# Query/key bias add moved to the Scalar engine, with the rotary products reworked on the Vector engine and their semaphores recounted

A Trainium2 kernel in raw Bass, reviewed for correctness before it was run.

## The reference

~~~python
import numpy as np
import jax
import jax.numpy as jnp
def _softmax(x, axis=-1):
    return jax.nn.softmax(x, axis=axis)
def _gelu(x):
    return jax.nn.gelu(x, approximate=True)
def _silu(x):
    return jax.nn.silu(x)
def _sigmoid(x):
    return jax.nn.sigmoid(x)
def _layernorm(x, axis=-1, eps=1e-05):
    m = jnp.mean(x, axis=axis, keepdims=True)
    v = jnp.var(x, axis=axis, keepdims=True)
    return (x - m) / jnp.sqrt(v + eps)
def _scatter_add(tgt, idx, src, axis=0):
    return tgt.at[idx].add(src)
def _segment_sum(src, seg, n):
    return jax.ops.segment_sum(src, seg, n)
kernel_name = 'mk_flamingo_gated_d1_seqx_r4_896e5e'
def setup_inputs(seed: int=0):
    np.random.seed(seed)
    _w = jnp.asarray
    def _rec_inputs():
        import jax
        import jax.numpy as jnp
        _rk = jax.random.key(seed)
        x = -0.0002928 + 1 * jax.random.normal(jax.random.fold_in(_rk, 1), (32, 256, 256), jnp.float32)
        _lenS = 256 - jax.random.randint(jax.random.fold_in(_rk, 7), (32,), 0, max(1, 256 // 4) + 1, jnp.int32)
        _lenS2 = 256 - jax.random.randint(jax.random.fold_in(_rk, 8), (32,), 0, max(1, 256 // 4) + 1, jnp.int32)
        _ctx_1024P = jax.random.normal(jax.random.fold_in(_rk, 11), (32, 16, 256), jnp.float32)
        _ctx_1024c = jax.random.dirichlet(jax.random.fold_in(_rk, 511), 0.3 * jnp.ones((16,), jnp.float32), (32, 256))
        _ctx_1024t = jnp.einsum('bsk,bkd->bsd', _ctx_1024c, _ctx_1024P)
        _ctx_1024t = _ctx_1024t * jax.lax.rsqrt(jnp.mean(jnp.square(_ctx_1024t)) + 1e-12) * 0.953939
        ctx_1024 = -1.39393e-06 + 0.999914 * (_ctx_1024t + 0.3 * jax.random.normal(jax.random.fold_in(_rk, 611), (32, 256, 256), jnp.float32))
        _g = jax.random.normal(jax.random.fold_in(_rk, 9001), (2, 1), jnp.float32)
        _g = jnp.sign(_g) * jnp.maximum(jnp.abs(_g), 1.0) + (_g == 0) * 1.0
        g_xattn = _g[0]
        g_ffn = _g[1]
        return (x, ctx_1024, g_xattn, g_ffn)
    x, ctx_1024, g_xattn, g_ffn = _rec_inputs()
    def _L0_xattn_setup():
        import jax, jax.numpy as jnp
        import numpy as np
        H = 16
        D_MODEL = 256
        D_K = D_MODEL // H
        WINDOW = 50
        ROPE_BASE = 10000.0
        def _rope_tables(seq_len, dim, dtype):
            inv_freq = 1.0 / ROPE_BASE ** (jnp.arange(0, dim, 2, dtype=jnp.float32) / dim)
            t = jnp.arange(seq_len, dtype=jnp.float32)
            freqs = t[:, None] * inv_freq[None, :]
            emb = jnp.concatenate([freqs, freqs], axis=-1)
            return (jnp.cos(emb).astype(dtype), jnp.sin(emb).astype(dtype))
        def _rotate_half(x):
            d = x.shape[-1] // 2
            return jnp.concatenate([-x[..., d:], x[..., :d]], axis=-1)
        key = jax.random.key(seed)
        ks = jax.random.split(key, 11)
        B, S = (2, 512)
        scale = 1.0 / np.sqrt(D_MODEL)
        inp = {'query': jax.random.normal(ks[0], (B, S, D_MODEL), jnp.float32), 'key': jax.random.normal(ks[1], (B, S, D_MODEL), jnp.float32), 'value': jax.random.normal(ks[2], (B, S, D_MODEL), jnp.float32), 'Wq': jax.random.normal(ks[3], (D_MODEL, D_MODEL), jnp.float32) * scale, 'bq': jnp.zeros((D_MODEL,), jnp.float32), 'Wk': jax.random.normal(ks[4], (D_MODEL, D_MODEL), jnp.float32) * scale, 'bk': jnp.zeros((D_MODEL,), jnp.float32), 'Wv': jax.random.normal(ks[5], (D_MODEL, D_MODEL), jnp.float32) * scale, 'bv': jnp.zeros((D_MODEL,), jnp.float32), 'Wo': jax.random.normal(ks[6], (D_MODEL, D_MODEL), jnp.float32) * scale, 'bo': jnp.zeros((D_MODEL,), jnp.float32)}
        return inp
    _L0_xattn_all = _L0_xattn_setup()
    _L0_xattn_in = {k: v for k, v in _L0_xattn_all.items() if k in ('Wq', 'bq', 'Wk', 'bk', 'Wv', 'bv', 'Wo', 'bo')}
    del _L0_xattn_all
    def _L0_ffn_setup():
        import jax, jax.numpy as jnp
        import numpy as np
        BLOCK = 32
        W_BITS = 4
        ACT_BITS = 16
        def act_qdq(x):
            qmax = 2.0 ** (ACT_BITS - 1) - 1.0
            scale = jnp.maximum(jnp.max(jnp.abs(x)) / qmax, 1e-12)
            return jnp.clip(jnp.round(x / scale), -qmax - 1.0, qmax) * scale
        def fixed_qdq_u16(x):
            scale = 1.0 / 65536.0
            return jnp.clip(jnp.round(x / scale), 0.0, 65535.0) * scale
        def lpbq_dequant(w):
            O, I = w.shape
            qmax = 2.0 ** (W_BITS - 1) - 1.0
            wb = w.reshape(O, I // BLOCK, BLOCK)
            s = jnp.maximum(jnp.max(jnp.abs(wb), axis=-1, keepdims=True) / qmax, 1e-12)
            wq = jnp.clip(jnp.round(wb / s), -qmax - 1.0, qmax) * s
            return wq.reshape(O, I)
        key = jax.random.key(seed)
        k1, k2, k3, k4 = jax.random.split(key, 4)
        B, S, H, I = (2, 1024, 256, 768)
        x = jax.random.normal(k1, (B, S, H), jnp.float32)
        w_gate = jax.random.normal(k2, (I, H), jnp.float32) * 0.02
        w_up = jax.random.normal(k3, (I, H), jnp.float32) * 0.02
        w_down = jax.random.normal(k4, (H, I), jnp.float32) * 0.02
        return {'x': x, 'w_gate': w_gate, 'w_up': w_up, 'w_down': w_down}
    _L0_ffn_all = _L0_ffn_setup()
    _L0_ffn_in = {k: v for k, v in _L0_ffn_all.items() if k in ('w_gate', 'w_up', 'w_down')}
    del _L0_ffn_all
    return {'x': x, 'ctx_1024': ctx_1024, 'g_xattn': g_xattn, 'g_ffn': g_ffn, 'L0_xattn_Wq': _L0_xattn_in['Wq'], 'L0_xattn_bq': _L0_xattn_in['bq'], 'L0_xattn_Wk': _L0_xattn_in['Wk'], 'L0_xattn_bk': _L0_xattn_in['bk'], 'L0_xattn_Wv': _L0_xattn_in['Wv'], 'L0_xattn_bv': _L0_xattn_in['bv'], 'L0_xattn_Wo': _L0_xattn_in['Wo'], 'L0_xattn_bo': _L0_xattn_in['bo'], 'L0_ffn_w_gate': _L0_ffn_in['w_gate'], 'L0_ffn_w_up': _L0_ffn_in['w_up'], 'L0_ffn_w_down': _L0_ffn_in['w_down']}
def reference(x, ctx_1024, g_xattn, g_ffn, L0_xattn_Wq, L0_xattn_bq, L0_xattn_Wk, L0_xattn_bk, L0_xattn_Wv, L0_xattn_bv, L0_xattn_Wo, L0_xattn_bo, L0_ffn_w_gate, L0_ffn_w_up, L0_ffn_w_down):
    import jax
    import jax.numpy as jnp
    def _L0_xattn_ref(query, key, value, Wq, bq, Wk, bk, Wv, bv, Wo, bo):
        import jax, jax.numpy as jnp
        import numpy as np
        H = 16
        D_MODEL = 256
        D_K = D_MODEL // H
        WINDOW = 50
        ROPE_BASE = 10000.0
        def _rope_tables(seq_len, dim, dtype):
            inv_freq = 1.0 / ROPE_BASE ** (jnp.arange(0, dim, 2, dtype=jnp.float32) / dim)
            t = jnp.arange(seq_len, dtype=jnp.float32)
            freqs = t[:, None] * inv_freq[None, :]
            emb = jnp.concatenate([freqs, freqs], axis=-1)
            return (jnp.cos(emb).astype(dtype), jnp.sin(emb).astype(dtype))
        def _rotate_half(x):
            d = x.shape[-1] // 2
            return jnp.concatenate([-x[..., d:], x[..., :d]], axis=-1)
        B, S, _ = query.shape
        def proj(x, W, b):
            return (x @ W.T + b).reshape(B, S, H, D_K).transpose(0, 2, 1, 3)
        q = proj(query, Wq, bq)
        k = proj(key, Wk, bk)
        v = proj(value, Wv, bv)
        cos, sin = _rope_tables(S, D_K, q.dtype)
        q = q * cos + _rotate_half(q) * sin
        k = k * cos + _rotate_half(k) * sin
        scores = jnp.einsum('bhqd,bhkd->bhqk', q, k) / np.sqrt(D_K)
        idx = jnp.arange(S)
        dist = jnp.abs(idx[None, :] - idx[:, None])
        scores = jnp.where(dist <= WINDOW, scores, jnp.asarray(-1000000000.0, scores.dtype))
        p = jax.nn.softmax(scores, axis=-1)
        out = jnp.einsum('bhqk,bhkd->bhqd', p, v)
        out = out.transpose(0, 2, 1, 3).reshape(B, S, D_MODEL)
        return out @ Wo.T + bo
    def _L0_ffn_ref(x, w_gate, w_up, w_down):
        import jax, jax.numpy as jnp
        import numpy as np
        BLOCK = 32
        W_BITS = 4
        ACT_BITS = 16
        def act_qdq(x):
            qmax = 2.0 ** (ACT_BITS - 1) - 1.0
            scale = jnp.maximum(jnp.max(jnp.abs(x)) / qmax, 1e-12)
            return jnp.clip(jnp.round(x / scale), -qmax - 1.0, qmax) * scale
        def fixed_qdq_u16(x):
            scale = 1.0 / 65536.0
            return jnp.clip(jnp.round(x / scale), 0.0, 65535.0) * scale
        def lpbq_dequant(w):
            O, I = w.shape
            qmax = 2.0 ** (W_BITS - 1) - 1.0
            wb = w.reshape(O, I // BLOCK, BLOCK)
            s = jnp.maximum(jnp.max(jnp.abs(wb), axis=-1, keepdims=True) / qmax, 1e-12)
            wq = jnp.clip(jnp.round(wb / s), -qmax - 1.0, qmax) * s
            return wq.reshape(O, I)
        x = act_qdq(x)
        up = act_qdq(x @ lpbq_dequant(w_up).T)
        gate = act_qdq(x @ lpbq_dequant(w_gate).T)
        sig = fixed_qdq_u16(jax.nn.sigmoid(gate))
        gate = act_qdq(gate * sig)
        o = act_qdq(gate * up)
        return o @ lpbq_dequant(w_down).T
    x = x + jnp.tanh(g_xattn[0]) * _L0_xattn_ref(_layernorm(x, axis=-1), ctx_1024, ctx_1024, L0_xattn_Wq, L0_xattn_bq, L0_xattn_Wk, L0_xattn_bk, L0_xattn_Wv, L0_xattn_bv, L0_xattn_Wo, L0_xattn_bo)
    x = x + jnp.tanh(g_ffn[0]) * _L0_ffn_ref(_layernorm(x, axis=-1), L0_ffn_w_gate, L0_ffn_w_up, L0_ffn_w_down)
    return x
_drawn_inputs = setup_inputs
def setup_inputs(seed=0):
    import zlib
    import numpy as np
    out = dict(_drawn_inputs(seed))
    spreads = {'L0_xattn_bq': (0.0, 0.498),
     'L0_xattn_bk': (0.0, 0.8),
     'L0_xattn_bv': (0.0, 0.1),
     'L0_xattn_bo': (0.0, 0.1)}
    factors = {}
    for name, (base, spread) in spreads.items():
        noise = np.random.default_rng([zlib.crc32(name.encode()), seed]).standard_normal(out[name].shape)
        drawn = base * np.exp(spread * noise) if base else spread * noise
        out[name] = jnp.asarray(drawn.astype(out[name].dtype))
    for name, factor in factors.items():
        out[name] = (out[name] * factor).astype(out[name].dtype)
    return out
~~~

## The kernel before

This version passed the check below.

Parts that the change does not touch are left out, as marked.

~~~python
from contextlib import ExitStack
import numpy as np
import concourse.bass as bass
from concourse import mybir
F32 = mybir.dt.float32
BF16 = mybir.dt.bfloat16
F16 = mybir.dt.float16
I16 = mybir.dt.int16
U16 = mybir.dt.uint16
ALU = mybir.AluOpType
ACT = mybir.ActivationFunctionType
X = mybir.AxisListType.X
XY = mybir.AxisListType.XY
RMAX = bass.bass_isa.ReduceOp.max
P = 128
B, S, D = 32, 256, 256
H, DK = 16, 16
HALF = DK // 2
I = 768
WINDOW = 50
BLOCK, WQMAX = 32, 7.0
AQMAX = 32767.0
EPS_LN, EPS_Q = 1e-5, 1e-12
WTOP = 2048.0
PRODUCTS = ((0, 0), (0, 1), (1, 0))
T = S // P
C = D // P
SPAN = P + WINDOW
FAR = S - SPAN
PAIRS = H // 2
SLOTS = PAIRS
NBUF = 3
HALVES = 2
STACK_Q = (0, 0, 0, 1, 1, 2)
STACK_K = (0, 1, 2, 0, 1, 0)
STACK = len(STACK_Q) * DK
SHIFT = 2
OUT = 2 * DK
TILE = 512
RING = 6
LATE = 4
class Batch:
    def __init__(self, rnd, unit, late):
# ... lines 44 to 46 left out
        self.real = 0 <= self.n < B
    def before(self, k):
        return Batch(self.rnd, self.buf, k)
def ring_tile(probs, b, pair, c):
# ... lines 51 to 58 left out
def prepare(nc, dram, w, banks, keep):
    with ExitStack() as ctx:
        def sb(name, shape, dt=F32):
            return ctx.enter_context(nc.sbuf_tensor(name, shape, dt))
        def sem(name):
            return ctx.enter_context(nc.semaphore(name))
# ... lines 65 to 97 left out
        def _(sp):
            sp.dma_start(keep["ident"][:], dram["ident"]).then_inc(ident_in, 16)
            for n in ffn[:1] + attn + ffn[1:]:
# ... lines 101 to 103 left out
                if n == ffn[0]:
# ... lines 105 to 110 left out
                    sp.dma_start(grow[:, 1:2], w["g_ffn"].rearrange("(a n) -> a n", a=1)).then_inc(bias_in, 16)
            sp.dma_start(keep["cos"][:], dram["cos"]).then_inc(consts_in, 16)
            sp.dma_start(keep["sin"][:], dram["sin"]).then_inc(consts_in, 16)
            sp.dma_start(keep["band"][:], dram["band"]).then_inc(consts_in, 16)
            sp.wait_ge(part_step, 5)
            for k in range(3):
                for t in range(T):
                    sp.dma_start(keep["bias"][k:k + 1, t * D:(t + 1) * D], bpart[:, k, :]).then_inc(bias_rows, 16)
            sp.wait_ge(bias_rows, 96)
            sp.wait_ge(consts_in, 48)
# ... lines 121 to 131 left out
        def _(dve):
# ... lines 133 to 140 left out
            for m, n in enumerate(ffn):
# ... lines 142 to 168 left out
                for k in range(banks_used, banks_used + nat[n].shape[1] // (4 * P)):
                    dve.wait_ge(bank_copied, k + 1)
                    _, _, _, dst, rows = plan[k][0]
                    at = place(plan[k])
                    nc.vector.tensor_tensor(dst[1][:, at:at + 4 * P], banks[k % 4][:], dst[0][:, at:at + 4 * P],
                                            ALU.subtract).then_inc(low_parts, 1)
                banks_used = k + 1
            dve.wait_ge(low_parts, len(plan) - len(attn))
        @block.gpsimd
        def _(pool):
            for m in range(len(ffn)):
                pool.wait_ge(scales_max, m + 1)
                nc.gpsimd.partition_all_reduce(smax[:, 2 * m + 1:2 * m + 2], smax[:, 2 * m:2 * m + 1], P, RMAX)\
                    .then_inc(scales_spread, 1)
                if m < 2:
                    src, dst = ((brow, brest), (brest, brest2))[m]
                    pool.wait_ge(part_step, 2 * m + 1)
                    nc.gpsimd.tensor_tensor(dst[:], src[:], bpart[:, m, :], ALU.subtract).then_inc(part_step, 1)
        @block.tensor
        def _(pe):
            pe.wait_ge(ones_set, 6)
            for k, blks in enumerate(plan):
# ... lines 191 to 201 left out
                else:
                    pe.wait_ge(weight_quantised, ffn.index(n) + 1)
                if k >= 4:
                    pe.wait_ge(bank_copied, k - 3)
# ... lines 206 to 221 left out
        def _(act):
# ... lines 223 to 229 left out
            for k, blks in enumerate(plan):
                act.wait_ge(blocks_transposed, k + 1)
                at = place(blks)
                if blks[0][0] in ("Wq", "Wk"):
                    for q, (_, o, c, dst, _) in enumerate(blks):
# ... lines 235 to 238 left out
                else:
                    nc.scalar.activation(blks[0][3][0][:, at:at + 4 * P], banks[k % 4][:], ACT.Copy).then_inc(bank_copied, 1)
                if k == len(attn) + 2:
                    act.wait_ge(out_bias_made, 1)
# ... lines 243 to 248 left out
            act.wait_ge(blocks_transposed, len(plan) + 1)
            nc.scalar.activation(keep["qk_bias"][:], banks[6][:, 0:4], ACT.Copy).then_inc(bank_copied, 1)
            nc.scalar.activation(keep["tanh"][:], banks[4][:, 0:2], ACT.Tanh).then_inc(bank_copied, 1)
            act.wait_ge(bank_copied, len(plan) + 2)
def attention(nc, dram, x, ctx_in, scratch, banks, keep):
    with ExitStack() as ctx:
        def sb(name, shape, dt=F32):
            return ctx.enter_context(nc.sbuf_tensor(name, shape, dt))
        def sem(name):
            return ctx.enter_context(nc.semaphore(name))
# ... lines 259 to 265 left out
        xT, cT = sb("xT", [P, C, S]), sb("cT", [P, C, S])
        by_cos = {n: sb(f"{n}_cos", [P, W2]) for n in "qk"}
        by_sin = {n: sb(f"{n}_sin", [P, W2]) for n in "qk"}
        rot = by_cos
        parts = {n: sb(f"{n}_parts", [P, 3, 2 * S], BF16) for n in "qk"}
        rest = by_sin
        q_stack, k_stack = bufs("q_stack", [P, H, S], BF16), bufs("k_stack", [P, H, S], BF16)
        V = bufs("V", [P, T * H, OUT])
# ... lines 274 to 285 left out
        score_bank, scoreT_bank, out_bank = banks[0:2], banks[2:4], banks[4:6]
        bank_a, bank_b = banks[6], banks[7]
        shift_bank = (out_bank[1], out_bank[0])
        x_loaded, c_loaded = sem("x_loaded"), sem("c_loaded")
        xres_loaded = [sem(f"xres_loaded{k}") for k in range(NBUF)]
        parts_stored = {n: sem(f"{n}_parts_stored") for n in "qk"}
        stack_loaded = {n: [sem(f"{n}_stack_loaded{k}") for k in range(NBUF)] for n in "qk"}
        shift_loaded = [[sem(f"shift_loaded{h}_{k}") for k in range(NBUF)] for h in range(HALVES)]
        x2_stored = [sem(f"x2_stored{k}") for k in range(NBUF)]
        consts_set, ones_rows_set = sem("consts_set"), sem("ones_rows_set")
        stats_taken, moments_taken = sem("stats_taken"), sem("moments_taken")
        x_normed = sem("x_normed")
        multiplied = {n: sem(f"{n}_multiplied") for n in "qk"}
        rest_ready = {n: sem(f"{n}_rest_ready") for n in "qk"}
        low_ready = {n: sem(f"{n}_low_ready") for n in "qk"}
        max_taken = sem("max_taken")
        shift_high, shift_ready = sem("shift_high"), sem("shift_ready")
        rden_ready, out_normed = sem("rden_ready"), sem("out_normed")
        x2_ready, stats2_taken, moments2_taken = sem("x2_ready"), sem("stats2_taken"), sem("moments2_taken")
        x2_normed, xmax_taken = sem("x2_normed"), sem("xmax_taken")
        cT_copied, xT_copied, v_copied = sem("cT_copied"), sem("xT_copied"), sem("v_copied")
        high_ready = {n: sem(f"{n}_high_ready") for n in "qk"}
        mid_ready = {n: sem(f"{n}_mid_ready") for n in "qk"}
        shiftT_copied, exp_done = sem("shiftT_copied"), sem("exp_done")
        outT_copied, attT_copied, xn2T_copied = sem("outT_copied"), sem("attT_copied"), sem("xn2T_copied")
        scale_steps, scale_ready = sem("scale_steps"), sem("ln_scale_ready")
        scale2_steps, scale2_ready = sem("scale2_steps"), sem("ln_scale2_ready")
        rotated = {n: sem(f"{n}_rotated") for n in "qk"}
        below_cut, band_cut = sem("below_cut"), sem("band_cut")
        pool_ready = sem("pool_reduction_ready")
        c_transposed, x_transposed = sem("c_transposed"), sem("x_transposed")
        projected = {n: sem(f"{n}_projected") for n in "qkv"}
        shift_transposed = sem("shift_transposed")
        scored, scoredT, weighted = sem("scored"), sem("scoredT"), sem("weighted")
# ... lines 320 to 334 left out
        S_FIRST, ST_FIRST, PV_FIRST = 11, 18, 20
        block = ctx.enter_context(nc.Block())
        @block.sync
        def _(sp):
            def load_x(b):
                if not b.real:
                    return
                reached(sp, x_transposed, b.before(1), 1, 1)
                sp.dma_start(x_in[:], rows_x[b.n]).then_inc(x_loaded, 16)
                reached(sp, c_transposed, b.before(1), 1, 1)
                sp.dma_start(c_in[:], rows_c[b.n]).then_inc(c_loaded, 16)
            def load_residual(b):
                if not b.real:
                    return
                bb = b.before(NBUF)
                if bb.n >= 0:
                    sp.wait_ge(x2_stored[b.buf], bb.rnd * 16 + 16)
# ... lines 352 to 362 left out
            def load_stacks(b, n):
# ... lines 364 to 366 left out
                reached(sp, parts_stored[n], b, 16, 16)
                reached(sp, scoredT, b.before(NBUF), 2 * PAIRS, 2 * PAIRS)
                row = 0
                for g in range(3):
# ... lines 371 to 399 left out
        def _(pool):
            def scale_of(b, taken, steps_done, ready, mom, small, out):
                if not b.real:
                    return
                consts = keep["lnconst"]
                reached(pool, taken, b, T, T)
                nc.gpsimd.tensor_tensor(small[:, 0:T], mom[:, :, 1], consts[:, 0:T], ALU.add).then_inc(steps_done, 1)
                nc.gpsimd.tensor_tensor(small[:, T:2 * T], mom[:, :, 0], consts[:, 2 * T:3 * T], ALU.mult)\
                    .then_inc(steps_done, 1)
                reached(pool, steps_done, b, 3, 2)
                nc.gpsimd.tensor_tensor(out[:, 0:T], small[:, 0:T], consts[:, T:2 * T], ALU.pow).then_inc(steps_done, 1)
                reached(pool, steps_done, b, 3, 3)
                nc.gpsimd.tensor_tensor(out[:, T:2 * T], small[:, T:2 * T], out[:, 0:T], ALU.mult).then_inc(ready, 1)
            def rotate(b, n):
                if not b.real:
                    return
                reached(pool, multiplied[n], b, 4, 4)
                nc.gpsimd.tensor_tensor(rot[n][:], by_cos[n][:], by_sin[n][:], ALU.add).then_inc(rotated[n], 1)
            def cut(b, pair):
                if not b.real:
                    return
                for c in range(T):
                    off = c * WINDOW
                    t = ring_tile(probs, b, pair, c)
                    reached(pool, exp_done, b, 2 * PAIRS, 2 * pair + c + 1)
                    n = P - 1 - WINDOW + off
                    nc.gpsimd.affine_select(out=t[:, :, 0:n], in_=t[:, :, 0:n], pattern=[[0, 2], [1, n]],
                                            compare_op=ALU.is_ge, fill=0.0, base=WINDOW - off,
                                            channel_multiplier=-1).then_inc(below_cut, 1)
                for c in range(T):
                    off = c * WINDOW
                    t = ring_tile(probs, b, pair, c)
                    reached(pool, below_cut, b, 2 * PAIRS, 2 * pair + c + 1)
                    n = WINDOW + 1 + off
                    nc.gpsimd.affine_select(out=t[:, :, n:SPAN], in_=t[:, :, n:SPAN], pattern=[[0, 2], [-1, SPAN - n]],
                                            compare_op=ALU.is_ge, fill=0.0, base=WINDOW + off - n,
                                            channel_multiplier=1).then_inc(band_cut, 1)
            def steps(rnd, unit):
                for slot in range(SLOTS):
# ... lines 439 to 448 left out
                    if slot == 5:
                        low(pool, nc.gpsimd, Batch(rnd, unit, 0), "q")
            run(steps)
            nc.gpsimd.partition_all_reduce(keep["peak"][:, 6:7], keep["lnconst"][:, 0:1], P, RMAX).then_inc(pool_ready, 1)
            pool.wait_ge(pool_ready, 1)
        @block.scalar
        def _(act):
            def copy_out(b, done, per, k, src, dst, signal, free=()):
                if not b.real:
                    return
                reached(act, done, b, per, k)
                for f in free:
                    reached(act, *f)
                nc.scalar.activation(dst, src, ACT.Copy).then_inc(signal, 1)
            def normalise(b, src, dst, scale, ready, signal):
                reached(act, ready, b, 1, 1)
                for t in range(T):
                    nc.scalar.activation(dst[:, t, :], src[:, t, :], ACT.Identity, scale=scale[:, t:t + 1],
                                         bias=scale[:, T + t:T + t + 1]).then_inc(signal, 1)
            def high(b, n):
                if not b.real:
                    return
                reached(act, rotated[n], b, 1, 1)
                reached(act, parts_stored[n], b.before(1), 16, 16)
                nc.scalar.activation(parts[n][:, 0, :], rot[n][:], ACT.Copy).then_inc(high_ready[n], 1)
            def middle(b, n):
                if not b.real:
                    return
                reached(act, rest_ready[n], b, 1, 1)
                nc.scalar.activation(parts[n][:, 1, :], rest[n][:], ACT.Copy).then_inc(mid_ready[n], 1)
            def exps(b, pair):
                if not b.real:
# ... lines 481 to 487 left out
            def shift_copy(b, half):
                if not b.real:
                    return
                reached(act, shift_transposed, b, HALVES, half + 1)
                bb = b.before(1)
                if bb.n >= 0:
                    act.wait_ge(shift_loaded[half][bb.buf], bb.rnd * 16 * SHIFT + 16 * SHIFT)
                nc.scalar.activation(shiftT[half][:], shift_bank[half][0:SHIFT * 8, 0:S // 2].bitcast(BF16), ACT.Copy)\
                    .then_inc(shiftT_copied, 1)
            def copy_outT(b, half):
                copy_out(b, weighted, PAIRS, PAIRS // 2 * (half + 1), out_bank[half][:],
                         outT[:, 2 * half:2 * half + 2, :].rearrange("p a t -> p (a t)"), outT_copied,
                         [(out_transposed, b.before(1), HALVES, half + 1)])
            def steps(rnd, unit):
                nxt, b0, b1, b2, b3, b4 = (Batch(rnd, unit, k) for k in range(-1, 5))
                for slot in range(SLOTS):
                    if slot == 0:
                        copy_outT(b3, 0)
                        copy_out(b0, c_transposed, 1, 1, bank_a[:], cT[:].rearrange("p c t -> p (c t)"), cT_copied,
                                 [(projected["v"], b0.before(1), 1, 1)])
                    if slot == 1:
                        copy_out(b0, x_transposed, 1, 1, bank_a[:], xT[:].rearrange("p c t -> p (c t)"), xT_copied,
                                 [(projected["q"], b0.before(1), 1, 1)])
                    if slot == 3:
                        high(b0, "k")
                    if slot == 4:
                        shift_copy(b2, 1)
                        copy_outT(b3, 1)
                        middle(b0, "k")
                        high(b0, "q")
                    if slot == 5:
                        if b0.n == 0:
                            act.wait_ge(consts_set, 2 * NBUF)
                        if b0.real:
                            copy_out(b0, projected["v"], 1, 1, bank_b[:].rearrange("p (h d) -> p h d", d=DK),
                                     V[b0.buf][:, :, 0:DK], v_copied, [(weighted, b0.before(NBUF), PAIRS, PAIRS)])
                        middle(b0, "q")
                    if slot == 6:
                        if b4.real:
                            reached(act, x2_transposed, b4, 1, 1)
                            nc.scalar.activation(keep["xnT"][:, :, b4.n * S:(b4.n + 1) * S],
                                                 bank_b[:].rearrange("p (c t) -> p c t", c=C), ACT.Copy)\
                                .then_inc(xn2T_copied, 1)
                    if slot == 7:
                        copy_out(b3, att_transposed, 1, 1, bank_a[:], attT[:].rearrange("p c t -> p (c t)"),
                                 attT_copied, [(att_projected, b3.before(1), 1, 1)])
                        if nxt.real:
                            normalise(nxt, x_in, xn, scale, scale_ready, x_normed)
                    pair, late = pair_at(slot, ST_FIRST)
                    exps(Batch(rnd, unit, late), pair)
                    if slot == 4 and b4.real:
                        reached(act, x2_transposed, b4.before(1), 1, 1)
                        normalise(b4, x2[b4.buf], xn2, scale2, scale2_ready, x2_normed)
                    if slot == 7:
# ... lines 542 to 544 left out
        def _(dve):
            for k in range(NBUF):
                nc.vector.memset(V[k][:], 0.0).then_inc(consts_set, 1)
            dve.wait_ge(consts_set, NBUF)
            for k in range(NBUF):
                nc.vector.memset(V[k][:, :, DK:DK + 1], 1.0).then_inc(consts_set, 1)
            dve.wait_ge(consts_set, 2 * NBUF)
            def statistics(b, src, st, mom, taken, aggregated):
                for t in range(T):
                    nc.vector.bn_stats(st[:, t, :], src[:, t, :]).then_inc(taken, 1)
                for t in range(T):
                    reached(dve, taken, b, T, t + 1)
                    nc.vector.bn_aggr(mom[:, t, :], st[:, t, :]).then_inc(aggregated, 1)
            def rope(b, n, bank):
                if not b.real:
                    return
                reached(dve, projected[n], b, 1, 1)
                if n == "q":
                    reached(dve, low_ready[n], b.before(1), 1, 1)
                bias = keep["qk_bias"][:, 2 * "qk".index(n):2 * "qk".index(n) + 2]
                for half in range(2):
                    at = half * S
                    nc.vector.scalar_tensor_tensor(by_cos[n][:, at:at + S], bank[:, at:at + S], bias[:, half:half + 1],
                                                   keep["cos"][:], ALU.add, ALU.mult).then_inc(multiplied[n], 1)
                    nc.vector.scalar_tensor_tensor(by_sin[n][:, S - at:2 * S - at], bank[:, at:at + S], bias[:, half:half + 1],
                                                   keep["sin"][:, S - at:2 * S - at], ALU.add, ALU.mult)\
                        .then_inc(multiplied[n], 1)
            def remainder(b, n):
                if not b.real:
                    return
                reached(dve, high_ready[n], b, 1, 1)
                nc.vector.tensor_tensor(rest[n][:], rot[n][:], parts[n][:, 0, :], ALU.subtract)\
                    .then_inc(rest_ready[n], 1)
            def maxima(b, pair):
                if not b.real:
                    return
                for t in range(T):
                    reached(dve, scored, b, 2 * PAIRS, 2 * pair + t + 1)
                    for e in range(2):
                        h = 2 * pair + e
                        mine = score_bank[t][:, e * SPAN:(e + 1) * SPAN]
                        ins = nc.vector.tensor_tensor_reduce(
                            out=mine, in0=mine, in1=keep["band"][:, t, :],
                            scale=1.0, scalar=-3e38, op0=ALU.add, op1=ALU.max, accum_out=smax[b.buf][:, t, h:h + 1])
                    ins.then_inc(max_taken, 1)
            def shift_parts(b, half):
                if not b.real:
                    return
                reached(dve, max_taken, b, 2 * PAIRS, PAIRS * (half + 1))
                reached(dve, shift_transposed, b.before(1), HALVES, half + 1)
                src = smax[b.buf][:, :, half * 8:half * 8 + 8]
                nc.vector.tensor_scalar(shift[:, :, half, 0, :], src, -1.0, None, ALU.mult).then_inc(shift_high, 1)
# ... lines 597 to 599 left out
            def divide(b, half):
# ... lines 601 to 606 left out
                reached(dve, rden_ready, b, HALVES, half + 1)
                reached(dve, att_transposed, b.before(1), 1, 1)
                heads = PAIRS // HALVES
                for c in range(C):
                    at = c * P + half * heads * DK
                    ins = nc.vector.tensor_tensor(
                        att[:, :, at:at + heads * DK].rearrange("p t (h d) -> p t h d", d=DK), src[:, :, c::2, 0:DK],
                        mine[:, :, c::2].unsqueeze(3).to_broadcast([P, T, heads, DK]), ALU.mult)
                ins.then_inc(out_normed, 1)
            def residual(b):
# ... lines 617 to 619 left out
                reached(dve, att_projected, b, 1, 1)
                nc.vector.scalar_tensor_tensor(x2[b.buf][:].rearrange("p t d -> p (t d)"), bank_b[:],
                                               keep["tanh"][:, 0:1], x2[b.buf][:].rearrange("p t d -> p (t d)"),
                                               ALU.mult, ALU.add).then_inc(x2_ready, 1)
                reached(dve, x2_ready, b, 1, 1)
                statistics(b, x2[b.buf], stats2, moments2, stats2_taken, moments2_taken)
            def steps(rnd, unit):
                nxt, b0, b1, b2, b3, b4 = (Batch(rnd, unit, k) for k in range(-1, 5))
                for slot in range(SLOTS):
                    if slot == 0:
                        residual(b4)
                    if slot == 1 and 0 <= b0.n < NBUF:
                        nc.vector.memset(k_stack[b0.n][STACK:P, :, :], 1.0).then_inc(ones_rows_set, 1)
                    if slot == 2:
                        rope(b0, "k", bank_b)
                        divide(b3, 0)
                    if slot == 3:
                        shift_parts(b2, 1)
                        rope(b0, "q", bank_a)
                    if slot == 4:
                        remainder(b0, "k")
                    if slot == 5:
                        low(dve, nc.vector, b0, "k")
                        remainder(b0, "q")
                    if slot == 7:
                        shift_parts(b1, 0)
                    pair, late = pair_at(slot, S_FIRST)
                    maxima(Batch(rnd, unit, late), pair)
                    if slot == 5:
                        divide(b3, 1)
                    if slot == 4 and nxt.real:
# ... lines 651 to 659 left out
        def _(pe):
            ident, identb = keep["ident"], keep["identb"]
            def transpose4(bank, src):
                for t in range(T):
                    for c in range(C):
                        last = nc.tensor.transpose(bank[:, c * S + t * P:c * S + (t + 1) * P],
                                                   src[:, t * D + c * P:t * D + (c + 1) * P], ident[:])
                return last
            def project_rows(bank, srcT, weight, biased):
                if biased:
                    nc.tensor.matmul(bank[:], keep["ones3"][:], keep["bias"][:], start=True, stop=True,
                                     skip_group_check=True)
                for t in range(T):
                    out = bank[:, t * D:(t + 1) * D]
                    for c in range(C):
                        last = nc.tensor.matmul(out, srcT[:, c, t * P:(t + 1) * P], weight[:, c * D:(c + 1) * D],
                                                start=(c == 0 and not biased), stop=(c == C - 1),
                                                skip_group_check=biased)
                return last
            def project_dims(bank, srcT, weight):
                for half in range(2):
                    for c in range(C):
                        last = nc.tensor.matmul(bank[:, half * S:(half + 1) * S],
                                                weight[:, c * D + half * P:c * D + (half + 1) * P], srcT[:, c, :],
                                                start=(c == 0), stop=(c == C - 1))
                return last
            def scores(b, pair):
# ... lines 687 to 691 left out
                for t in range(T):
                    reached(pe, max_taken, b, 2 * PAIRS, 2 * pair + t - 1)
                    bank = score_bank[t]
                    for e in range(2):
                        h = 2 * pair + e
                        last = nc.tensor.matmul(bank[:, e * SPAN:(e + 1) * SPAN],
                                                q_stack[b.buf][0:STACK, h, t * P:(t + 1) * P],
                                                k_stack[b.buf][0:STACK, h, t * FAR:t * FAR + SPAN],
# ... lines 700 to 751 left out
                    for quad in range(2):
                        last = nc.tensor.transpose(out_bank[half][:, (2 * t + quad) * P:(2 * t + quad + 1) * P],
                                                   outT[:, 2 * half + quad, t * P:(t + 1) * P], ident[:])
                last.then_inc(out_transposed, 1)
            def steps(rnd, unit):
                b0, b1, b2, b3, b4 = (Batch(rnd, unit, k) for k in range(5))
                for slot in range(SLOTS):
                    if slot == 0 and b0.real:
                        reached(pe, c_loaded, b0, 16, 16)
                        if b4.real:
                            reached(pe, attT_copied, b4, 1, 1)
                        else:
                            reached(pe, multiplied["q"], b0.before(1), 4, 4)
                        transpose4(bank_a, c_in[:].rearrange("p t d -> p (t d)")).then_inc(c_transposed, 1)
                    if slot == 1 and b0.real:
                        reached(pe, x_normed, b0, T, T)
                        reached(pe, cT_copied, b0, 1, 1)
                        transpose4(bank_a, xn[:].rearrange("p t d -> p (t d)")).then_inc(x_transposed, 1)
                    if slot == 6 and b4.real:
                        if b0.real:
                            reached(pe, v_copied, b0, 1, 1)
                        reached(pe, x2_normed, b4, T, T)
                        transpose4(bank_b, xn2[:].rearrange("p t d -> p (t d)")).then_inc(x2_transposed, 1)
                    if slot == 5 and b0.real:
                        reached(pe, multiplied["k"], b0, 4, 4)
                        project_rows(bank_b, cT, keep["WvT"], False).then_inc(projected["v"], 1)
                    if slot == 5:
                        out_rows(b3, 1)
                    if slot == 7 and b3.real:
                        reached(pe, out_normed, b3, HALVES, 2)
                        if b0.real:
                            reached(pe, multiplied["q"], b0, 4, 4)
                        elif b4.real:
                            reached(pe, attT_copied, b4, 1, 1)
                        transpose4(bank_a, att[:].rearrange("p t d -> p (t d)")).then_inc(att_transposed, 1)
                    pair, late = pair_at(slot, S_FIRST)
                    scores(Batch(rnd, unit, late), pair)
                    if slot == 1 and b0.real:
                        reached(pe, cT_copied, b0, 1, 1)
                        if b4.real:
                            reached(pe, x2_ready, b4, 1, 1)
                        else:
                            reached(pe, v_copied, b0.before(1), 1, 1)
                        project_dims(bank_b, cT, keep["WkT"]).then_inc(projected["k"], 1)
                    if slot == 1:
                        out_rows(b3, 0)
                    if slot == 2 and b0.real:
                        reached(pe, xT_copied, b0, 1, 1)
                        project_dims(bank_a, xT, keep["WqT"]).then_inc(projected["q"], 1)
                    if slot == 3:
                        if b3.real:
                            reached(pe, out_normed, b3, HALVES, 1)
                        shift_rows(b2, 1)
                    if slot == 7:
                        if b3.real:
# ... lines 807 to 810 left out
                            reached(pe, attT_copied, b3, 1, 1)
                            project_rows(bank_b, attT, keep["WoT"], True).then_inc(att_projected, 1)
                        shift_rows(b1, 0)
                    pair, late = pair_at(slot, ST_FIRST)
# ... lines 815 to 818 left out
def feed_forward(nc, scratch, out, psum, banks, keep):
    TILES = B * S // TILE
    F = I // P
    HF = F // 2
    UW = HF * TILE
    UNITS = 2 * TILES
    with ExitStack() as ctx:
        def sb(name, shape, dt=F32):
            return ctx.enter_context(nc.sbuf_tensor(name, shape, dt))
        def sem(name):
            return ctx.enter_context(nc.semaphore(name))
# ... lines 830 to 838 left out
        def x_part(j, part):
            return x_parts[:, :, bass.ds(j * (2 * TILE) + part * TILE, TILE)]
        def inner_products(pe, bank, weights, j, f):
            for c in range(C):
                for k, (xp, wp) in enumerate(PRODUCTS):
                    last = nc.tensor.matmul(bank[:], weights[wp][:, c * I + f * P:c * I + (f + 1) * P],
                                            x_parts[:, c, bass.ds(j * (2 * TILE) + xp * TILE, TILE)],
                                            start=(c == 0 and k == 0), stop=(c == C - 1 and k == len(PRODUCTS) - 1))
# ... lines 847 to 865 left out
        with ExitStack() as c1:
            def sb1(name, shape, dt=F32):
                return c1.enter_context(nc.sbuf_tensor(name, shape, dt))
            def sem1(name):
                return c1.enter_context(nc.semaphore(name))
# ... lines 871 to 885 left out
            @block.gpsimd
            def _(pool):
                pool.wait_ge(asked, 1)
                nc.gpsimd.partition_all_reduce(col(X_MAX), peak[:, 0:1], P, RMAX).then_inc(reduced, 1)
            @block.vector
# ... lines 891 to 956 left out
        with ExitStack() as c2:
            def sb2(name, shape, dt=F32):
                return c2.enter_context(nc.sbuf_tensor(name, shape, dt))
            def sem2(name):
                return c2.enter_context(nc.semaphore(name))
# ... lines 962 to 991 left out
            @block.gpsimd
            def _(pool):
                pool.wait_ge(asked, 3)
                nc.gpsimd.partition_all_reduce(col(G_MAX), peak[:, 0:1], P, RMAX).then_inc(reduced, 1)
                nc.gpsimd.partition_all_reduce(probe[:, 0:1], peak[:, 1:2], P, RMAX).then_inc(reduced, 1)
# ... lines 997 to 1075 left out
        with ExitStack() as c3:
            def sb3(name, shape, dt=F32):
                return c3.enter_context(nc.sbuf_tensor(name, shape, dt))
            def sem3(name):
                return c3.enter_context(nc.semaphore(name))
            N = 2
# ... lines 1082 to 1110 left out
            @block.gpsimd
            def _(pool):
                pool.wait_ge(asked, 4)
                nc.gpsimd.partition_all_reduce(col(U_MAX), peak[:, 0:1], P, RMAX).then_inc(reduced, 1)
                pool.wait_ge(asked, 6)
                nc.gpsimd.partition_all_reduce(col(H_MAX), peak[:, 1:2], P, RMAX).then_inc(reduced, 1)
            @block.vector
# ... lines 1118 to 1213 left out
        with ExitStack() as c4:
            def sb4(name, shape, dt=F32):
                return c4.enter_context(nc.sbuf_tensor(name, shape, dt))
            def sem4(name):
                return c4.enter_context(nc.semaphore(name))
# ... lines 1219 to 1222 left out
            SUB = TILE // P
# ... lines 1224 to 1233 left out
            BT = TILE // S
# ... lines 1235 to 1264 left out
            @block.gpsimd
            def _(pool):
                pool.wait_ge(asked, 7)
                nc.gpsimd.partition_all_reduce(col(O_MAX), peak[:, 4:5], P, RMAX).then_inc(reduced, 1)
            @block.vector
# ... lines 1270 to 1358 left out
def build(nc, dram, x, ctx_in, w, out):
    unit = I // P * TILE // 2
    gate = nc.dram_tensor("gate_scratch", (B * S // TILE, P, unit), F32, kind="Internal").ap()
    up = nc.dram_tensor("up_scratch", (B * S // TILE, 2, P, unit), I16, kind="Internal").ap()
    sig = nc.dram_tensor("sig_scratch", (B * S // TILE, 2, P, unit), U16, kind="Internal").ap()
    x2 = nc.dram_tensor("x2_scratch", (B, P, T, D), F32, kind="Internal").ap()
    scratch = {"gate": gate, "up": up, "sig": sig, "x2": x2}
    for n in "qk":
        parts = nc.dram_tensor(f"{n}_parts_scratch", (NBUF, 3, DK, H * S), BF16, kind="Internal").ap()
# ... lines 1368 to 1373 left out
    with ExitStack() as ctx:
        def sb(name, shape, dt=F32):
            return ctx.enter_context(nc.sbuf_tensor(name, shape, dt))
        psum = ctx.enter_context(nc.psum_tensor("psum", [P, 8 * 512], F32))
# ... lines 1378 to 1387 left out
        with ExitStack() as before_ffn:
            def sba(name, shape, dt=F32):
                return before_ffn.enter_context(nc.sbuf_tensor(name, shape, dt))
# ... lines 1391 to 1411 left out
_INS = ["x", "ctx_1024", "g_xattn", "g_ffn", "L0_xattn_Wq", "L0_xattn_bq", "L0_xattn_Wk", "L0_xattn_bk",
        "L0_xattn_Wv", "L0_xattn_bv", "L0_xattn_Wo", "L0_xattn_bo", "L0_ffn_w_gate", "L0_ffn_w_up", "L0_ffn_w_down"]
def kernel(**inputs):
# ... lines 1415 to 1421 left out
    for name in _INS:
        a = _np.ascontiguousarray(inputs[name])
        arrays[f"in_{name}"] = a
        aps[name] = nc.dram_tensor(f"in_{name}", a.shape, _mybir.dt.from_np(a.dtype), kind="ExternalInput").ap()
    dram = {}
    for name, a in tables().items():
        a = a.astype(ml_dtypes.bfloat16) if name == "band" else a
        arrays[f"table_{name}"] = a
        dram[name] = nc.dram_tensor(f"table_{name}", a.shape, _mybir.dt.from_np(a.dtype), kind="ExternalInput").ap()
    out = nc.dram_tensor("out", (B, S, D), F32, kind="ExternalOutput").ap()
# ... lines 1432 to 1436 left out
~~~

## The change

The rotary step used four Vector-engine instructions per projection, each reading half a PSUM bank and adding the bias again. Now the Scalar engine evacuates the bank once, adding the bias on the way, into `by_cos`. The Vector engine then makes the sine product from the half-swapped view and the cosine product in place, each as one full-width SBUF instruction. A new semaphore pair `biased` releases the projection banks as soon as the Scalar engine has read them, and `multiplied` now counts two per batch.

~~~diff
--- before.py
+++ after.py
@@ -294,8 +294,9 @@
         x2_stored = [sem(f"x2_stored{k}") for k in range(NBUF)]
         consts_set, ones_rows_set = sem("consts_set"), sem("ones_rows_set")
         stats_taken, moments_taken = sem("stats_taken"), sem("moments_taken")
         x_normed = sem("x_normed")
+        biased = {n: sem(f"{n}_biased") for n in "qk"}
         multiplied = {n: sem(f"{n}_multiplied") for n in "qk"}
         rest_ready = {n: sem(f"{n}_rest_ready") for n in "qk"}
         low_ready = {n: sem(f"{n}_low_ready") for n in "qk"}
         max_taken = sem("max_taken")
@@ -412,9 +413,9 @@
                 nc.gpsimd.tensor_tensor(out[:, T:2 * T], small[:, T:2 * T], out[:, 0:T], ALU.mult).then_inc(ready, 1)
             def rotate(b, n):
                 if not b.real:
                     return
-                reached(pool, multiplied[n], b, 4, 4)
+                reached(pool, multiplied[n], b, 2, 2)
                 nc.gpsimd.tensor_tensor(rot[n][:], by_cos[n][:], by_sin[n][:], ALU.add).then_inc(rotated[n], 1)
             def cut(b, pair):
                 if not b.real:
                     return
@@ -464,8 +465,18 @@
                 reached(act, ready, b, 1, 1)
                 for t in range(T):
                     nc.scalar.activation(dst[:, t, :], src[:, t, :], ACT.Identity, scale=scale[:, t:t + 1],
                                          bias=scale[:, T + t:T + t + 1]).then_inc(signal, 1)
+            def add_bias(b, n, bank):
+                if not b.real:
+                    return
+                reached(act, projected[n], b, 1, 1)
+                reached(act, rest_ready[n], b.before(1), 1, 1)
+                for half in range(2):
+                    at = half * S
+                    k = 2 * "qk".index(n) + half
+                    nc.scalar.activation(by_cos[n][:, at:at + S], bank[:, at:at + S], ACT.Identity,
+                                         bias=keep["qk_bias"][:, k:k + 1]).then_inc(biased[n], 1)
             def high(b, n):
                 if not b.real:
                     return
                 reached(act, rotated[n], b, 1, 1)
@@ -507,9 +518,12 @@
                                  [(projected["v"], b0.before(1), 1, 1)])
                     if slot == 1:
                         copy_out(b0, x_transposed, 1, 1, bank_a[:], xT[:].rearrange("p c t -> p (c t)"), xT_copied,
                                  [(projected["q"], b0.before(1), 1, 1)])
+                    if slot == 2:
+                        add_bias(b0, "k", bank_b)
                     if slot == 3:
+                        add_bias(b0, "q", bank_a)
                         high(b0, "k")
                     if slot == 4:
                         shift_copy(b2, 1)
                         copy_outT(b3, 1)
@@ -554,22 +568,22 @@
                     nc.vector.bn_stats(st[:, t, :], src[:, t, :]).then_inc(taken, 1)
                 for t in range(T):
                     reached(dve, taken, b, T, t + 1)
                     nc.vector.bn_aggr(mom[:, t, :], st[:, t, :]).then_inc(aggregated, 1)
-            def rope(b, n, bank):
-                if not b.real:
-                    return
-                reached(dve, projected[n], b, 1, 1)
+            def rope(b, n):
+                if not b.real:
+                    return
+                reached(dve, biased[n], b, 2, 2)
                 if n == "q":
                     reached(dve, low_ready[n], b.before(1), 1, 1)
-                bias = keep["qk_bias"][:, 2 * "qk".index(n):2 * "qk".index(n) + 2]
-                for half in range(2):
-                    at = half * S
-                    nc.vector.scalar_tensor_tensor(by_cos[n][:, at:at + S], bank[:, at:at + S], bias[:, half:half + 1],
-                                                   keep["cos"][:], ALU.add, ALU.mult).then_inc(multiplied[n], 1)
-                    nc.vector.scalar_tensor_tensor(by_sin[n][:, S - at:2 * S - at], bank[:, at:at + S], bias[:, half:half + 1],
-                                                   keep["sin"][:, S - at:2 * S - at], ALU.add, ALU.mult)\
-                        .then_inc(multiplied[n], 1)
+                halves = [P, 2, S]
+                straight = by_cos[n][:].rearrange("p (a t) -> p a t", a=2)
+                nc.vector.tensor_tensor(by_sin[n][:].rearrange("p (a t) -> p a t", a=2), straight[:, ::-1, :],
+                                        keep["sin"][:].rearrange("p (a t) -> p a t", a=2), ALU.mult)\
+                    .then_inc(multiplied[n], 1)
+                reached(dve, multiplied[n], b, 2, 1)
+                nc.vector.tensor_tensor(straight, straight, keep["cos"][:].unsqueeze(1).to_broadcast(halves), ALU.mult)\
+                    .then_inc(multiplied[n], 1)
             def remainder(b, n):
                 if not b.real:
                     return
                 reached(dve, high_ready[n], b, 1, 1)
@@ -630,13 +644,13 @@
                         residual(b4)
                     if slot == 1 and 0 <= b0.n < NBUF:
                         nc.vector.memset(k_stack[b0.n][STACK:P, :, :], 1.0).then_inc(ones_rows_set, 1)
                     if slot == 2:
-                        rope(b0, "k", bank_b)
+                        rope(b0, "k")
                         divide(b3, 0)
                     if slot == 3:
                         shift_parts(b2, 1)
-                        rope(b0, "q", bank_a)
+                        rope(b0, "q")
                     if slot == 4:
                         remainder(b0, "k")
                     if slot == 5:
                         low(dve, nc.vector, b0, "k")
@@ -760,9 +774,9 @@
                         reached(pe, c_loaded, b0, 16, 16)
                         if b4.real:
                             reached(pe, attT_copied, b4, 1, 1)
                         else:
-                            reached(pe, multiplied["q"], b0.before(1), 4, 4)
+                            reached(pe, biased["q"], b0.before(1), 2, 2)
                         transpose4(bank_a, c_in[:].rearrange("p t d -> p (t d)")).then_inc(c_transposed, 1)
                     if slot == 1 and b0.real:
                         reached(pe, x_normed, b0, T, T)
                         reached(pe, cT_copied, b0, 1, 1)
@@ -772,16 +786,16 @@
                             reached(pe, v_copied, b0, 1, 1)
                         reached(pe, x2_normed, b4, T, T)
                         transpose4(bank_b, xn2[:].rearrange("p t d -> p (t d)")).then_inc(x2_transposed, 1)
                     if slot == 5 and b0.real:
-                        reached(pe, multiplied["k"], b0, 4, 4)
+                        reached(pe, biased["k"], b0, 2, 2)
                         project_rows(bank_b, cT, keep["WvT"], False).then_inc(projected["v"], 1)
                     if slot == 5:
                         out_rows(b3, 1)
                     if slot == 7 and b3.real:
                         reached(pe, out_normed, b3, HALVES, 2)
                         if b0.real:
-                            reached(pe, multiplied["q"], b0, 4, 4)
+                            reached(pe, biased["q"], b0, 2, 2)
                         elif b4.real:
                             reached(pe, attT_copied, b4, 1, 1)
                         transpose4(bank_a, att[:].rearrange("p t d -> p (t d)")).then_inc(att_transposed, 1)
                     pair, late = pair_at(slot, S_FIRST)
~~~

## The check

The check is the build for the chip, then a run in the instruction-level simulator with its race detector on. The run must end, and the outputs must be finite and agree with the reference within bounds. The ways it can end:

A. it passes
B. a data race: two accesses to the same memory (SBUF, PSUM or DRAM) that nothing orders, a PSUM bank conflict among them
C. a semaphore race: a wait that different increments can meet, or an increment or clear that is not ordered with a wait and can change what the wait sees
D. deadlock or hang: instructions wait on each other for ever, whether the build finds the cycle, the simulator stops, or the run times out
E. NaN or inf turns up in an output or on the way
F. wrong values: finite, but they differ from the reference by more than the check allows
G. a read of memory that was never written or still holds another tile's data, or an access out of bounds
H. the build refuses the kernel: no space, an operand or instruction that the hardware rules do not allow, or a check of the builder such as low-precision accumulation
I. the chip stops the program with an error

## The review, before the run

**`by_cos` (also `rot`).** This buffer has the most writers, so it carries the most risk.
- The order within a batch is: ACT writes it, DVE reads it for the sine product, DVE overwrites it in place, Pool writes the sum, ACT `high` reads it, and DVE `remainder` reads it.
- ACT to DVE is `reached(dve, biased[n], b, 2, 2)`.
- The in-place product cannot overtake the swapped read, because `reached(dve, multiplied[n], b, 2, 1)` stands between them.
- DVE to Pool is `reached(pool, multiplied[n], b, 2, 2)`.
- For the next batch, `add_bias` waits `reached(act, rest_ready[n], b.before(1), 1, 1)`. `rest_ready` comes from `remainder`, which waited for `high_ready`, which waited for `rotated`. All the earlier uses are covered.

**`by_sin` (also `rest`).**
- For q, `low_ready["q"]` of the previous batch is still awaited before the write.
- For k, `low` runs earlier on DVE itself, as before.
- Pool's read of the previous batch is ordered through `rotated`, `high_ready` and `remainder`.

**PSUM bank_b.**
- The k projection is signalled by `projected["k"]` on its last matmul, and ACT waits for that.
- The next write is V at slot 5, which waits `reached(pe, biased["k"], b0, 2, 2)`.
- DVE's other use, `residual`, is closed by `x2_ready` before the k projection.

**PSUM bank_a.**
- ACT reads the q projection at slot 3. The next write is at slot 7 behind `biased["q"]`, or at the following slot 0.
- At slot 0 the `b4.real` branch waits `attT_copied`. That copy follows the slot-7 transpose, which itself waited `biased["q"]`. The other branch waits `biased["q"]` directly.
- DVE no longer reads this bank in `rope`, so dropping PE's `multiplied` wait exposes nothing there.
- Score banks and the `divide` reads have their own `max_taken` and `out_normed` waits.

**Counts.** Batch n raises `biased[n]` from 2n to 2n+2 (two ACT halves) and `multiplied[n]` from 2n to 2n+2 (two DVE products). Every visible wait uses base 2. Each semaphore is raised by one in-order engine, so no value is ambiguous. For batch 0, `before(1)` asks for at most zero. A leftover wait at 4 per batch in the unshown lines would hang, but all visible uses were converted.

**Deadlock.**
- ACT slot 2 waits for PE's k projection in slot 1. That needs `cT_copied` (ACT slot 0) and `x2_ready` (DVE slot 0).
- ACT slot 3 waits for PE's q projection in slot 2. That needs `xT_copied` (ACT slot 1), and the scores before it need DVE slot 1.
- DVE slots 2 and 3 wait for those ACT instructions, which precede the same slot's `exps`. `add_bias` q also precedes `high` k.
- The `rest_ready` waits look back one batch, to DVE slots 4 and 5. No cycle appears.

**Indices and layout.**
- The old code wrote `by_sin` half 1 from bank half 0 and half 0 from bank half 1, each with the sine of the destination half. `straight[:, ::-1, :]` against `sin` gives the same pairing.
- `cos` is [P, S], and `unsqueeze(1).to_broadcast([P, 2, S])` repeats it for both halves.
- Bias column `2 * "qk".index(n) + half` matches the old slice.

**Numerics.** The Identity activation is one fp32 scale-and-add with scale 1, followed by fp32 products, so it is the same arithmetic as before. The Trainium skill's "ScalarE: Activation LUTs" allows a [P, 1] bias operand, and `normalise` already uses that form.

**Operand rules.** Both SBUF inputs of each product start at partition 0. The in-place output has exactly its input's pattern, and two-input fp32 has no two-port mode that could split it. `qk_bias` is written and awaited at the end of `prepare`. Two more semaphores leave the count under the 256 on the core, of which some are reserved.

**Least trusted place.** `straight[:, ::-1, :]` is the only negative step visible. It needs the slicer to yield count 2, start S and step -S, and needs the footprint logic to accept that. A step of -256 elements fits a signed 16-bit field, and the Trainium skill's "SBUF — State Buffer" records VectorE reads with a backwards step. The remaining risk is a builder refusal.

Chances: A 0.77, B 0.04, C 0.01, D 0.05, E 0.01, F 0.02, G 0.01, H 0.08, I 0.01.

Forecast: A

## The result

The version passed the check. It also gave the right result on a Trainium2 chip.

## An earlier try

An earlier version of this change failed with a data race:

~~~text
RaceCondition: Single-core race (core 0)
WRITE(k_cos) without proper synchronization with prior op READ(k_cos) which is DVE instruction #54, but this WRITE is only synchronized with DVE instructions through #52.
Prior Instruction I-7236 : DVE TensorTensor wait:S[k_biased]>=2 out=[dt.float32@k_sin_set:[[512, 128], [1, 512]]] in=[dt.float32@k_cos_set+256:[[512, 128], [-256, 2], [1, 256]], dt.float32@sin_set:[[512, 128], [1, 512]]] op=AluOpType.mult  update:S[k_multiplied]++1
Current Instruction I-7237 : DVE TensorTensor out=[dt.float32@k_cos_set:[[512, 128], [1, 512]]] in=[dt.float32@k_cos_set:[[512, 128], [1, 512]], dt.float32@cos_set:[[256, 128], [0, 2], [1, 256]]] op=AluOpType.mult  update:S[k_multiplied]++1
~~~

From that version to this one:

~~~diff
--- before.py
+++ after.py
@@ -574,18 +574,19 @@
                     return
                 reached(dve, biased[n], b, 2, 2)
                 if n == "q":
                     reached(dve, low_ready[n], b.before(1), 1, 1)
                 halves = [P, 2, S]
                 straight = by_cos[n][:].rearrange("p (a t) -> p a t", a=2)
                 nc.vector.tensor_tensor(by_sin[n][:].rearrange("p (a t) -> p a t", a=2), straight[:, ::-1, :],
                                         keep["sin"][:].rearrange("p (a t) -> p a t", a=2), ALU.mult)\
                     .then_inc(multiplied[n], 1)
+                reached(dve, multiplied[n], b, 2, 1)
                 nc.vector.tensor_tensor(straight, straight, keep["cos"][:].unsqueeze(1).to_broadcast(halves), ALU.mult)\
                     .then_inc(multiplied[n], 1)
             def remainder(b, n):
                 if not b.real:
                     return
                 reached(dve, high_ready[n], b, 1, 1)
                 nc.vector.tensor_tensor(rest[n][:], rot[n][:], parts[n][:, 0, :], ALU.subtract)\
                     .then_inc(rest_ready[n], 1)
             def maxima(b, pair):
~~~

## Why

**The in-place cosine product.** In `rope` the sine product reads all of `by_cos[n]` through `straight[:, ::-1, :]`. The cosine product then overwrites the same buffer with `nc.vector.tensor_tensor(straight, straight, ...)`. The order comes from `reached(dve, multiplied[n], b, 2, 1)`, which waits for the first product's own increment.

The earlier try decides this point, because it differs from the passing version by that one line. There the detector reported `WRITE(k_cos) without proper synchronization with prior op READ(k_cos)`, with both instructions on DVE. The write was synchronized `only ... through #52`, while the read was `#54`. Standing in the same engine's program order was therefore not enough.

The wait is also unambiguous. Two increments per batch make the first product's value odd, and the second product cannot add its own before that wait is met.

**The reversed view.** The same message shows how it was lowered: `k_cos_set+256` with `[-256, 2], [1, 256]`. It starts in the upper half and steps back, so output half 0 takes input half 1, as the old code did. The cosine table appears as `[0, 2], [1, 256]`, one table used for both halves. Without `::-1` each half would meet its own sine product and the values would be wrong (not run).

**The new counts.** `multiplied` falls from four to two per batch, and `rotate` now waits `reached(pool, multiplied[n], b, 2, 2)`. Had it kept four, Pool would wait for products that only the next batch makes. Those need `biased` of the next batch. `add_bias` would hold that back on `rest_ready` of this batch, which follows `high_ready` and `rotated`. The circle would close as a hang (not run).

**PSUM.** ACT is now the reader of the k and q projections, so PE's releases moved with it. `reached(pe, biased["k"], b0, 2, 2)` guards `bank_b` before the V projection. `biased["q"]` guards `bank_a` in slot 7, and in slot 0 when `b4` is not real. When `b4` is real, slot 0 waits `attT_copied`; that copy follows the slot-7 transpose of the same `att`, and it comes after the q `add_bias` in ACT's own order. Waiting for 1 instead of 2 would, in the first batch, let PE write while ACT reads the second half; in later batches the `max_taken` waits before `scores` also stand in between (not run).

**Reuse of `by_cos` in the next batch.** `add_bias` waits `reached(act, rest_ready[n], b.before(1), 1, 1)`. By then Pool, `high` and `remainder` have all finished with the buffer. The line is a second cover, since `middle` on the same engine already waits `rest_ready` of each batch before the next `add_bias`.

**Reuse of `by_sin`.** This buffer is also `rest`, and `middle` reads it on ACT. That read stands before the next batch's `add_bias` in ACT's stream, and `rope` waits for `biased`. For q, `low_ready` of the previous batch is awaited as well.

**Values.** The bias column `2 * "qk".index(n) + half` is the old slice, and the add and multiply stay in fp32.

**Not settled.** The bodies of `reached` and `low` are left out above. The message concerns `k` only; the `q` path is shown by the passing run alone. No run tested the counterfactuals marked above, and no timing is shown.

## On a chip

A simulator pass alone does not show real engine timing, but this version also gave the right result on a Trainium2 chip. No chip run of the earlier try is shown, so whether its missing wait would have corrupted data there is open; the Trainium skill's "VectorE: DVE Perf Modes" reports stale same-engine read-after-write results measured without a semaphore, while the flagged pair here is a write after a read.

## The review in hindsight

The forecast was right. The deciding step was: "The in-place product cannot overtake the swapped read, because `reached(dve, multiplied[n], b, 2, 1)` stands between them." The earlier try, which lacked exactly that line, failed there.

The place named as least trusted, `straight[:, ::-1, :]`, was accepted by the builder: the earlier try's message already shows it lowered to a step of -256.

The treatment of `by_sin` was thin. It says for k that "`low` runs earlier on DVE itself, as before". Order on DVE alone is what the detector refused in the earlier try, so that clause closes nothing by itself. A better closure runs through ACT. In slot 5 `low` for k stands before `remainder(b0, "q")` on DVE, `middle(b0, "q")` on ACT waits for that `rest_ready`, and the next k `add_bias` follows `middle` on ACT and raises the `biased` that the next k `rope` waits for. The list of `by_sin` readers also omits `middle`, which reads `rest` on ACT and is covered by the wait on `biased`.

The `rest_ready` wait was credited with ordering the reuse of `by_cos`. That is correct, but the review did not notice that `middle` already waits for the same value on the same engine.

## What to carry to other kernels

When two compute instructions on one engine other than TensorE touch the same buffer and one writes it, look for a semaphore wait or an explicit drain that covers the earlier one; the run above shows that program order on DVE did not satisfy the race detector. Fusing work in place creates such a pair where separate outputs had none. When a PSUM reader moves to another engine or the increments per batch change, move every release wait and recount every wait on that semaphore.
